# A change to a kernel

A Trainium2 kernel in Tile for eight cores. Each change is traced through the code before it is run; then its result is given, and at the end why.

## The inputs

From the reference program:

~~~python
kernel_name = 'mk_macaron_d1_jaxref_r2_a7ff87'
~~~

The reference program's inputs, by name, type and shape, before any split over the cores:

~~~text
L0_attn_x: bfloat16 [1, 4096, 1024]
L0_attn_W_in: bfloat16 [2048, 1024]
L0_attn_conv_w: bfloat16 [1024, 4]
L0_attn_conv_b: bfloat16 [1024]
L0_attn_W_xproj: bfloat16 [96, 1024]
L0_attn_W_dt: bfloat16 [1024, 64]
L0_attn_b_dt: bfloat16 [1024]
L0_attn_A_log: bfloat16 [1024, 16]
L0_attn_Dskip: bfloat16 [1024]
L0_attn_W_out: bfloat16 [1024, 1024]
L0_ffn_weight: bfloat16 [1024, 1024]
L0_ffn_bias: bfloat16 [1024]
~~~

## The kernel

This version passes the check below. Lines that stand in the diff are not repeated here, as marked.

~~~python
# ... lines 1 to 12 stand in the diff
ALU = mybir.AluOpType
AF = mybir.ActivationFunctionType
AX = mybir.AxisListType
P = 128
D = 1024
KB = D // P
NST = 16
NCH = 4
CT = 1024
GROUP = [list(range(8))]
LN_EPS = 1e-5
W_EPS = 1e-10
# ... lines 25 to 30 stand in the diff
        "L0_attn_W_dt": (ch, None),
        "L0_attn_b_dt": (ch,),
        "L0_attn_A_log": (ch, None),
        "L0_attn_Dskip": (ch,),
    }
def kernel(tc, ins, outs):
    nc = tc.nc
    ins = {k: v[tuple(slice(None) for _ in v.shape)] for k, v in ins.items()}
    outs = [o[tuple(slice(None) for _ in o.shape)] for o in outs]
    pid = nc.sync.partition_id()
# ... lines 41 to 84 stand in the diff
            if w == 1:
# ... lines 86 to 402 stand in the diff
~~~

## The check

Each version is built for the chip and then run in the instruction-level simulator with its race detector on. The run must end, and the outputs must be finite and agree with the reference within bounds. A version can fail by a data race, a semaphore race, a deadlock, NaN or inf, wrong values, a read of memory that it has not written, or a refusal by the build. The simulator fills memory that was never written with NaN and refuses most reads of bytes that still belong to an earlier tile. Tile gives a tile its slot at its first write; tiles of one tag take their slots in the order in which the code first writes them, while other ready work may be reordered; a deadlock over slots is found when the kernel is built.

## Change 1, to the kernel above

~~~diff
--- before.py
+++ after.py
@@ -1,12 +1,8 @@
+from contextlib import ExitStack
 import concourse.bass as bass
 import concourse.tile as tile
 from concourse import mybir
 from concourse.masks import make_identity
-from concourse.kernels.custom_comms.mesh import (
-    tile_mesh_allgather_device,
-    tile_mesh_reducescatter_device,
-    tile_mesh_alltoall_device,
-)
 F32 = mybir.dt.float32
 BF16 = mybir.dt.bfloat16
 F16 = mybir.dt.float16
@@ -25,6 +21,9 @@
 def input_shard_spec():
     ch = ("core_a", "core_b", "hbm")
     return {
+        "L0_attn_W_in": (None, ch),
+        "L0_attn_W_out": (None, ch),
+        "L0_ffn_weight": (None, ch),
         "L0_attn_conv_w": (ch, None),
         "L0_attn_conv_b": (ch,),
         "L0_attn_W_xproj": (None, ch),
@@ -41,44 +40,130 @@
     x_d = ins["L0_attn_x"].rearrange("a t d -> (a t) d")
     out_d = outs[0].rearrange("a t d -> (a t) d")
     bc_d = [nc.dram_tensor(f"bc_scratch{c}", [96, CT], F16) for c in range(NCH)]
-    from contextlib import ExitStack
     with ExitStack() as es:
         const = es.enter_context(tc.tile_pool(name="const", bufs=1))
         work = es.enter_context(tc.tile_pool(name="work", bufs=2))
         stage = es.enter_context(tc.tile_pool(name="stage", bufs=4))
         scanp = es.enter_context(tc.tile_pool(name="scanp", bufs=3))
-        bcp = es.enter_context(tc.tile_pool(name="bcp", bufs=4))
-        psw = es.enter_context(tc.tile_pool(name="psw", bufs=6, space=bass.MemoryType.PSUM))
+        bcp = es.enter_context(tc.tile_pool(name="bcp", bufs=2))
+        psw = es.enter_context(tc.tile_pool(name="psw", bufs=2, space=bass.MemoryType.PSUM))
         psy = es.enter_context(tc.tile_pool(name="psy", bufs=1, space=bass.MemoryType.PSUM))
-        flip = [0]
-        def evac(out, in_):
-            flip[0] ^= 1
-            if flip[0]:
-                nc.scalar.copy(out, in_)
-            else:
-                nc.vector.tensor_copy(out, in_)
-        xt = []
-        t0 = stage.tile([P, D], BF16, name="xt", bufs=4)
-        nc.sync.dma_start(t0[:], x_d[bass.ds(pid * P, P), :])
-        xt.append(t0)
-        wfs = [bcp.tile([P, 4, D], BF16, name=f"wf{i}", tag="bc") for i in range(2)]
-        w_d = ins["L0_ffn_weight"].rearrange("(b p) i -> p b i", p=P)
-        for b in range(0, KB, 2):
-            nc.sync.dma_start(wfs[b // 4][:, b % 4 : b % 4 + 2, :], w_d[:, b : b + 2, :])
+        es.enter_context(tc.manual_schedule())
+        def bank(tag, shape=(P, 512), dtp=F32):
+            return psw.tile(list(shape), dtp, name="ps_" + tag, tag=tag)
+        open_now = [0]
+        def collective(shared_outs, body, shared_ins=(), sems=1, stream=None, gap=1):
+            while open_now[0]:
+                yield
+            open_now[0] = 1
+            with tc.collective(
+                replica_groups=GROUP, shared_outs=shared_outs, shared_ins=list(shared_ins), sems=sems, stream=stream
+            ) as cc:
+                for _ in range(gap):
+                    yield
+                body(cc)
+            open_now[0] = 0
+            yield
+        def a2a(out, in_, out_sync=None):
+            def body(cc):
+                inc = cc.remote_dma_broadcast_einops(
+                    out, in_, remote_sem=cc.sems[0], rearrange="R P S F -> S P R F"
+                )
+                cc.wait_inc(cc.sems[0], inc, acquire=[out])
+            return collective([out], body)
+        def allgather(out, in_, stream=None):
+            def body(cc):
+                inc = cc.remote_dma_broadcast_einops(
+                    out, in_, remote_sem=cc.sems[0], repeat="R P F -> S P R F"
+                )
+                cc.wait_inc(cc.sems[0], inc, acquire=[out])
+            return collective([out], body, stream=stream)
+        def drain(*gens):
+            for g in gens:
+                for _ in g:
+                    pass
+        wfn = const.tile([P, KB, P], BF16, name="wfn")
+        nc.sync.dma_start(wfn[:], ins["L0_ffn_weight"].rearrange("(b p) i -> p b i", p=P))
+        xt = [stage.tile([P, D], BF16, name="xt") for _ in range(NCH)]
+        nc.sync.dma_start(xt[0][:], x_d[bass.ds(pid * P, P), :])
+        winn = bcp.tile([P, 2 * KB, P], BF16, name="winn", tag="bb")
+        w_in = ins["L0_attn_W_in"].rearrange("(b p) i -> p b i", p=P)
+        nc.sync.dma_start(winn[:, 0:KB, :], w_in[:, 0:KB, :])
+        nc.sync.dma_start(winn[:, KB:, :], w_in[:, KB:, :])
+        won = bcp.tile([P, KB, P], BF16, name="won", tag="cc")
+        nc.sync.dma_start(won[:], ins["L0_attn_W_out"].rearrange("(b p) i -> p b i", p=P))
         for c in range(1, NCH):
-            t = stage.tile([P, D], BF16, name="xt", bufs=4)
-            nc.sync.dma_start(t[:], x_d[bass.ds(pid * P + c * CT, P), :])
-            xt.append(t)
+            nc.sync.dma_start(xt[c][:], x_d[bass.ds(pid * P + c * CT, P), :])
         ident = const.tile([P, P], BF16, name="ident")
         make_identity(nc, ident[:])
-        ident16 = const.tile([P, P], F16, name="ident16")
-        nc.vector.tensor_copy(ident16[:], ident[:])
-        nident = const.tile([P, P], BF16, name="nident")
-        nc.vector.tensor_scalar_mul(nident[:], ident[:], -1.0)
         ones = const.tile([P, P], F32, name="ones")
         nc.vector.memset(ones[:], 1.0)
         mhalf = const.tile([P, 1], F32, name="mhalf")
         nc.vector.memset(mhalf[:], -0.5)
+        ident16 = const.tile([P, P], F16, name="ident16")
+        nc.vector.tensor_copy(ident16[:], ident[:])
+        acc = const.tile([P, 1], F32, name="acc")
+        nc.vector.tensor_reduce(acc[:], wfn[:], axis=AX.XY, op=ALU.add, apply_absolute_value=True)
+        accs = const.tile([P, 8, 1], F32, name="accs")
+        drain(allgather(accs[:], acc[:]))
+        def norm(halves, scale_ap, name, dtp, tag):
+            st = work.tile([P, 2, 6], F32, name="st")
+            for h in range(2):
+                nc.vector.bn_stats(st[:, h, :], halves[h])
+            mv = work.tile([P, 2], F32, name="mv")
+            nc.vector.bn_aggr(mv[:], st[:])
+            rs = work.tile([P, 1], F32, name="rs")
+            nc.vector.tensor_scalar(rs[:], mv[:, 1:2], LN_EPS, None, ALU.add)
+            nc.gpsimd.tensor_tensor(rs[:], rs[:], mhalf[:], ALU.pow)
+            yield
+            if scale_ap is not None:
+                nc.vector.tensor_scalar(rs[:], rs[:], scale_ap, None, ALU.mult)
+            xn = work.tile([P, D], dtp, name="xn", bufs=1)
+            for h in range(2):
+                nc.vector.tensor_scalar(
+                    xn[:, h * 512 : h * 512 + 512], halves[h], mv[:, 0:1], rs[:], ALU.subtract, ALU.mult
+                )
+            yield
+            pt = bank(tag, (P, KB, P), dtp)
+            idt = ident if dtp == BF16 else ident16
+            for j in range(KB):
+                nc.tensor.transpose(pt[:, j, :], xn[:, j * P : j * P + P], idt[:])
+            yield
+            xnT = work.tile([P, KB, P], dtp, name=name)
+            nc.scalar.copy(xnT[:], pt[:])
+            return xnT
+        wfT = const.tile([P, KB, D], BF16, name="wfT")
+        winu = const.tile([P, KB, D], BF16, name="winu")
+        winz = const.tile([P, KB, D], BF16, name="winz")
+        woutT = const.tile([P, KB, D], BF16, name="woutT")
+        def transpose_shard(src, name, bufs=1):
+            pt = bank("pb", (P, KB, P), BF16)
+            for j in range(KB):
+                nc.tensor.transpose(pt[:, j, :], src[:, j, :], ident[:])
+            sh_t = work.tile([P, D], BF16, name=name, tag="wsh")
+            nc.scalar.copy(sh_t[:], pt[:].rearrange("p b i -> p (b i)"))
+            return sh_t
+        accp = bank("pc")
+        nc.tensor.matmul(accp[:, :8], ones[:], accs[:, :, 0], start=True, stop=True)
+        tot = const.tile([P, 1], F32, name="tot")
+        nc.vector.tensor_reduce(tot[:], accp[:, :8], axis=AX.X, op=ALU.add)
+        th = const.tile([P, 1], F32, name="th")
+        nc.vector.tensor_scalar(th[:], tot[:], 1.0 / (D * D), W_EPS, ALU.mult, ALU.add)
+        nth = const.tile([P, 1], F32, name="nth")
+        nc.vector.tensor_scalar_mul(nth[:], th[:], -0.5)
+        nc.vector.tensor_scalar_mul(th[:], th[:], 0.5)
+        tern = work.tile([P, KB, P], BF16, name="tern", tag="xnT")
+        tl = work.tile([P, KB, P], BF16, name="tl", tag="x1nT")
+        nc.vector.tensor_scalar(tl[:], wfn[:], nth[:], None, ALU.is_lt)
+        for h in range(2):
+            sl = slice(h * 4, h * 4 + 4)
+            nc.vector.scalar_tensor_tensor(tern[:, sl, :], wfn[:, sl, :], th[:, 0:1], tl[:, sl, :], ALU.is_gt, ALU.subtract)
+        sh = const.tile([P, 1], F32, name="sh")
+        nc.vector.tensor_scalar_mul(sh[:], tot[:], 0.5 / (D * D))
+        wsh = transpose_shard(tern, "wsh")
+        drain(allgather(wfT[:], wsh[:], stream="w"))
+        wsh = transpose_shard(winn[:, 0:KB, :], "wsh")
+        drain(allgather(winu[:], wsh[:], stream="w"))
         def load_col(name, key, w=1):
             raw = const.tile([P, w], BF16, name=name + "_r")
             src = ins[key]
@@ -86,317 +171,311 @@
                 src = src.unsqueeze(1)
             nc.scalar.dma_start(raw[:], src)
             f = const.tile([P, w], F32, name=name)
-            nc.vector.tensor_copy(f[:], raw[:])
-            return f
-        cw = load_col("cw", "L0_attn_conv_w", 4)
-        cb = load_col("cb", "L0_attn_conv_b")
-        bdt = load_col("bdt", "L0_attn_b_dt")
-        alog = load_col("alog", "L0_attn_A_log", NST)
-        dsk = load_col("dsk", "L0_attn_Dskip")
-        amat = const.tile([P, NST], F32, name="amat")
-        nc.scalar.activation(amat[:], alog[:], AF.Exp)
-        nc.vector.tensor_scalar_mul(amat[:], amat[:], -1.0)
-        cdiag = const.tile([P, 4, P], BF16, name="cdiag")
-        for k in range(4):
-            nc.vector.tensor_scalar_mul(cdiag[:, k, :], ident[:], cw[:, k : k + 1])
-        ddiag = const.tile([P, P], BF16, name="ddiag")
-        nc.vector.tensor_scalar_mul(ddiag[:], ident[:], dsk[:, 0:1])
+            return raw, f
+        biasr = const.tile([P, D], BF16, name="biasr")
+        nc.vector.memset(biasr[:], 0.0)
+        nc.scalar.dma_start(biasr[0:1, :], ins["L0_ffn_bias"].unsqueeze(0))
+        e0 = const.tile([P, P], BF16, name="e0")
+        nc.vector.memset(e0[:], 0.0)
+        nc.vector.memset(e0[0:1, :], 0.5)
+        cols = {}
+        for name, key, w in (
+            ("cw", "L0_attn_conv_w", 4), ("cb", "L0_attn_conv_b", 1), ("bdt", "L0_attn_b_dt", 1),
+            ("alog", "L0_attn_A_log", NST), ("dsk", "L0_attn_Dskip", 1),
+        ):
+            cols[name] = load_col(name, key, w)
         wxn = const.tile([96, P], BF16, name="wxn")
         nc.scalar.dma_start(wxn[:], ins["L0_attn_W_xproj"])
         wdn = const.tile([P, 64], BF16, name="wdn")
         nc.scalar.dma_start(wdn[:], ins["L0_attn_W_dt"])
-        biasr = const.tile([P, D], BF16, name="biasr")
-        nc.gpsimd.memset(biasr[:], 0.0)
-        nc.scalar.dma_start(biasr[0:1, :], ins["L0_ffn_bias"].unsqueeze(0))
-        e0 = const.tile([P, P], BF16, name="e0")
-        nc.vector.memset(e0[:], 0.0)
-        nc.vector.memset(e0[0:1, :], 0.5)
-        acc = const.tile([P, KB], F32, name="acc")
-        for b in range(KB):
-            if b % 2 == 0:
-                junk = work.tile([P, D], BF16, name="junk", tag="o", bufs=1)
-                nc.scalar.activation(junk[:], wfs[b // 4][:, b % 4, :], AF.Abs, accum_out=acc[:, b : b + 1])
-            else:
-                nc.vector.tensor_reduce(
-                    acc[:, b : b + 1], wfs[b // 4][:, b % 4, :], axis=AX.X, op=ALU.add, apply_absolute_value=True
-                )
-        accp = psw.tile([P, 512], F32, name="pw")
-        nc.tensor.matmul(accp[:, :KB], ones[:], acc[:], start=True, stop=True)
-        tot = const.tile([P, 1], F32, name="tot")
-        nc.vector.tensor_reduce(tot[:], accp[:, :KB], axis=AX.X, op=ALU.add)
-        sh = const.tile([P, 1], F32, name="sh")
-        nc.vector.tensor_scalar_mul(sh[:], tot[:], 0.5 / (D * D))
-        th = const.tile([P, 1], F32, name="th")
-        nc.vector.tensor_scalar(th[:], tot[:], 1.0 / (D * D), W_EPS, ALU.mult, ALU.add)
-        nc.vector.tensor_scalar_mul(th[:], th[:], 0.5)
-        nth = const.tile([P, 1], F32, name="nth")
-        nc.vector.tensor_scalar_mul(nth[:], th[:], -1.0)
-        wfT = const.tile([P, KB, D], BF16, name="wfT")
-        for b in range(KB):
-            g = work.tile([P, D], BF16, name="tg", tag="xnT")
-            nc.vector.tensor_scalar(g[:], wfs[b // 4][:, b % 4, :], th[:], None, ALU.is_gt)
-            l = work.tile([P, D], BF16, name="tl", tag="x1nT")
-            nc.vector.tensor_scalar(l[:], wfs[b // 4][:, b % 4, :], nth[:], None, ALU.is_lt)
-            for h in range(2):
-                pt = psw.tile([P, 4, P], F32, name="pw")
-                for j in range(4):
-                    ib = h * 4 + j
-                    nc.tensor.matmul(pt[:, j, :], g[:, ib * P : ib * P + P], ident[:], start=True, stop=False)
-                    nc.tensor.matmul(pt[:, j, :], l[:, ib * P : ib * P + P], nident[:], start=False, stop=True)
-                evac(wfT[:, h * 4 : h * 4 + 4, b * P : b * P + P], pt[:])
-        winT = const.tile([P, KB, 2 * D], BF16, name="winT")
-        woutT = const.tile([P, KB, D], BF16, name="woutT")
-        def load_wT(dst, src, b0, nb):
-            for bq in range(b0, b0 + nb, 4):
-                nat = bcp.tile([P, 4, D], BF16, name="nat", tag="bc")
-                nc.sync.dma_start(
-                    nat[:], src[bq * P : bq * P + 4 * P, :].rearrange("(b p) i -> p b i", p=P)
-                )
-                for i in range(4):
-                    b = bq + i
-                    pt = psw.tile([P, KB, P], BF16, name="pw")
-                    for j in range(KB):
-                        nc.tensor.transpose(pt[:, j, :], nat[:, i, j * P : j * P + P], ident[:])
-                    evac(dst[:, :, b * P : b * P + P], pt[:])
-        def small_w():
-            pt = psw.tile([P, P], BF16, name="pw")
+        wxT = const.tile([P, 96], BF16, name="wxT")
+        wdT = const.tile([96, P], BF16, name="wdT")
+        amat = const.tile([P, NST], F32, name="amat")
+        cdiag = const.tile([P, 4, P], BF16, name="cdiag")
+        ddiag = const.tile([P, P], BF16, name="ddiag")
+        cw, cb, bdt, alog, dsk = (cols[k][1] for k in ("cw", "cb", "bdt", "alog", "dsk"))
+        def small_consts():
+            for raw, f in cols.values():
+                nc.vector.tensor_copy(f[:], raw[:])
+            nc.scalar.activation(amat[:], alog[:], AF.Exp)
+            nc.vector.tensor_scalar_mul(amat[:], amat[:], -1.0)
+            for k in range(4):
+                nc.vector.tensor_scalar_mul(cdiag[:, k, :], ident[:], cw[:, k : k + 1])
+            nc.vector.tensor_scalar_mul(ddiag[:], ident[:], dsk[:, 0:1])
+            pt = bank("pb", (P, P), BF16)
             nc.tensor.transpose(pt[:, :96], wxn[:], ident[:96, :96])
-            wxT = const.tile([P, 96], BF16, name="wxT")
             nc.scalar.copy(wxT[:], pt[:, :96])
-            pt2 = psw.tile([P, P], BF16, name="pw")
+            pt2 = bank("pb", (P, P), BF16)
             nc.tensor.transpose(pt2[:64, :], wdn[:], ident[:])
-            wdT = const.tile([96, P], BF16, name="wdT")
             nc.vector.memset(wdT[:], 0.0)
             nc.scalar.copy(wdT[:64, :], pt2[:64, :])
-            return wxT, wdT
-        def norm(halves, scale_ap, name, dtp):
-            st = work.tile([P, 2, 6], F32, name="st")
-            for h in range(2):
-                nc.vector.bn_stats(st[:, h, :], halves[h])
-            mv = work.tile([P, 2], F32, name="mv")
-            nc.vector.bn_aggr(mv[:], st[:])
-            rs = work.tile([P, 1], F32, name="rs")
-            nc.vector.tensor_scalar(rs[:], mv[:, 1:2], LN_EPS, None, ALU.add)
-            nc.gpsimd.tensor_tensor(rs[:], rs[:], mhalf[:], ALU.pow)
-            if scale_ap is not None:
-                nc.vector.tensor_scalar(rs[:], rs[:], scale_ap, None, ALU.mult)
-            xn = work.tile([P, D], dtp, name="xn", bufs=1)
-            for h in range(2):
-                nc.vector.tensor_scalar(
-                    xn[:, h * 512 : h * 512 + 512], halves[h], mv[:, 0:1], rs[:], ALU.subtract, ALU.mult
-                )
-            pt = psw.tile([P, KB, P], dtp, name="pw")
-            idt = ident if dtp == BF16 else ident16
-            for j in range(KB):
-                nc.tensor.transpose(pt[:, j, :], xn[:, j * P : j * P + P], idt[:])
-            xnT = work.tile([P, KB, P], dtp, name=name)
-            nc.scalar.copy(xnT[:], pt[:])
-            return xnT
         def halves_of(t):
             return [t[:, 0:512], t[:, 512:1024]]
-        def ffn(src, xnT, dst, after=None):
-            pss = []
-            for h in range(2):
-                sl = slice(h * 512, h * 512 + 512)
-                ps = psw.tile([P, 512], F32, name="pw")
-                nc.tensor.matmul(ps[:], e0[:], biasr[:, sl], start=True, stop=False)
-                nc.tensor.matmul(ps[:], ident[:], src[:, sl], start=False, stop=False)
+        def ffn_half(src, xnT, h, tag):
+            sl = slice(h * 512, h * 512 + 512)
+            ps = bank(tag)
+            nc.tensor.matmul(ps[:], e0[:], biasr[:, sl], start=True, stop=False)
+            nc.tensor.matmul(ps[:], ident[:], src[:, sl], start=False, stop=False)
+            for k in range(KB):
+                nc.tensor.matmul(ps[:], xnT[:, k, :], wfT[:, k, sl], start=False, stop=(k == KB - 1))
+            return ps
+        x1nTs, ubufs, zTs, ucs, dts, dtus, yps = {}, {}, {}, {}, {}, {}, {}
+        def proj_half(w, x1nT, h, tag):
+            ps = bank(tag, (P, 4, P))
+            for j in range(4):
+                ob = h * 4 + j
                 for k in range(KB):
-                    nc.tensor.matmul(ps[:], xnT[:, k, :], wfT[:, k, sl], start=False, stop=(k == KB - 1))
-                nc.scalar.copy(dst[:, sl], ps[:])
-                pss.append(ps[:])
-                if after is not None:
-                    after(h)
-            return pss
-        x1s, x1nTs, ubufs, zTs, ucs, dts, dtus = {}, {}, {}, {}, {}, {}, {}
+                    nc.tensor.matmul(
+                        ps[:, j, :], w[:, k, ob * P : ob * P + P], x1nT[:, k, :], start=(k == 0), stop=(k == KB - 1)
+                    )
+            return ps
         def stage_a(c):
-            xnT = norm(halves_of(xt[c]), sh[:, 0:1], "xnT", BF16)
-            x1 = stage.tile([P, D], BF16, name="x1")
-            pss = ffn(xt[c], xnT, x1)
-            x1s[c] = x1
-            x1nT = norm(pss, None, "x1nT", F16)
+            x1 = xt[c]
+            xnT = yield from norm(halves_of(x1), sh[:, 0:1], "xnT", BF16, "pa")
+            yield
+            pss = [ffn_half(x1, xnT, 0, "pa")]
+            yield
+            pss.append(ffn_half(x1, xnT, 1, "pa"))
+            nc.scalar.copy(x1[:, 0:512], pss[0][:])
+            yield
+            nc.scalar.copy(x1[:, 512:1024], pss[1][:])
+            x1nT = yield from norm([p[:] for p in pss], None, "x1nT", F16, "pa")
             x1nTs[c] = x1nT
             yield
             uT = work.tile([P, KB, P], F16, name="uT", bufs=1)
-            for h in range(2):
-                ps = psw.tile([P, 4, P], F32, name="pw")
-                for j in range(4):
-                    ob = h * 4 + j
-                    for k in range(KB):
-                        nc.tensor.matmul(
-                            ps[:, j, :], winT[:, k, ob * P : ob * P + P], x1nT[:, k, :],
-                            start=(k == 0), stop=(k == KB - 1),
-                        )
-                nc.scalar.copy(uT[:, h * 4 : h * 4 + 4, :], ps[:])
-                yield
+            p0 = proj_half(winu, x1nT, 0, "pa")
+            yield
+            p1 = proj_half(winu, x1nT, 1, "pa")
+            nc.scalar.copy(uT[:, 0:4, :], p0[:])
+            yield
+            nc.scalar.copy(uT[:, 4:8, :], p1[:])
             ub = work.tile([P, 16 + CT], F16, name="ub")
             ubufs[c] = ub
-            tile_mesh_alltoall_device(
-                tc, ub[:, 16:].rearrange("p (r f) -> p r f", r=8), uT[:], replica_groups=GROUP
-            )
-            yield
-        def stage_b(c):
+            yield from a2a(ub[:, 16:].rearrange("p (r f) -> p r f", r=8), uT[:])
+        zps = {}
+        def stage_z(c, fin=True):
+            zps[c] = [proj_half(winz, x1nTs[c], 0, "pc")]
+            yield
+            zps[c].append(proj_half(winz, x1nTs[c], 1, "pc"))
+            yield
+            if fin:
+                silu_z(c)
+                yield
+        def silu_z(c):
+            zT = stage.tile([P, KB, P], F16, name="zT", bufs=3)
+            zTs[c] = zT
+            for h in range(2):
+                nc.scalar.activation(zT[:, h * 4 : h * 4 + 4, :], zps[c][h][:], AF.Silu)
+        def stage_b(c, with_z=True):
             ub = ubufs[c]
             if c == 0:
-                nc.gpsimd.memset(ub[:, 0:16], 0.0)
+                nc.vector.memset(ub[:, 0:16], 0.0)
             else:
                 nc.vector.tensor_copy(ub[:, 0:16], ubufs[c - 1][:, CT : CT + 16])
-            uc = work.tile([P, CT], F16, name="uc")
-            ucs[c] = uc
-            for h in range(2):
-                ps = psw.tile([P, 512], F32, name="pw")
+            pcv = []
+            for h in range(2):
+                ps = bank("pb")
                 for k in range(4):
                     o = 13 + k + h * 512
                     nc.tensor.matmul(ps[:], cdiag[:, k, :], ub[:, o : o + 512], start=(k == 0), stop=(k == 3))
-                nc.scalar.activation(uc[:, h * 512 : h * 512 + 512], ps[:], AF.Silu, bias=cb[:, 0:1])
+                pcv.append(ps)
+            if with_z:
+                yield from stage_z(c, False)
+            else:
+                yield
+            uc = work.tile([P, CT], F16, name="uc")
+            ucs[c] = uc
+            for h in range(2):
+                nc.scalar.activation(uc[:, h * 512 : h * 512 + 512], pcv[h][:], AF.Silu, bias=cb[:, 0:1])
+            if with_z:
+                silu_z(c)
+            yield
+            pxs = []
+            for h in range(2):
+                ps = bank("pb")
+                nc.tensor.matmul(ps[:96, :], wxT[:], uc[:, h * 512 : h * 512 + 512], start=True, stop=True)
+                pxs.append(ps)
+            yield
             pr = work.tile([96, CT], F16, name="pr", bufs=1)
             for h in range(2):
-                ps = psw.tile([P, 512], F32, name="pw")
-                nc.tensor.matmul(ps[:96, :], wxT[:], uc[:, h * 512 : h * 512 + 512], start=True, stop=True)
-                nc.scalar.copy(pr[:, h * 512 : h * 512 + 512], ps[:96, :])
+                nc.scalar.copy(pr[:, h * 512 : h * 512 + 512], pxs[h][:96, :])
             shd = work.tile([12, CT], F16, name="shd", bufs=1)
-            tile_mesh_reducescatter_device(tc, shd[:], pr[:], "R (S p) f -> S p f", replica_groups=GROUP)
+            def rs_body(cc):
+                inc = cc.remote_dma_broadcast_einops(
+                    shd[:], pr[:], remote_sem=cc.sems[0], reduce="R (S p) f -> S p f", op=ALU.add
+                )
+                cc.wait_inc(cc.sems[0], inc, acquire=[shd[:]], acquire_for_writing=[pr[:]])
+            yield from collective([shd[:]], rs_body, shared_ins=[pr[:]])
             xd = work.tile([96, CT], F16, name="xd", bufs=1)
             bcd = bc_d[c][:, :]
-            with tc.collective(replica_groups=GROUP, shared_outs=[xd[:], bcd], sems=2) as cc:
+            def ag_body(cc):
                 s0, s1 = cc.sems
                 i0 = cc.remote_dma_broadcast_einops(xd[:], shd[:], remote_sem=s0, repeat="R p f -> S (R p) f")
                 i1 = cc.remote_dma_broadcast_einops(bcd, shd[:], remote_sem=s1, repeat="R p f -> S (R p) f")
                 cc.wait_inc(s0, i0, acquire=[xd[:]])
                 cc.wait_inc(s1, i1, acquire=[bcd])
-            yield
-            x1nT = x1nTs[c]
-            zT = stage.tile([P, KB, P], F16, name="zT", bufs=3)
-            zTs[c] = zT
-            for h in range(2):
-                ps = psw.tile([P, 4, P], F32, name="pw")
-                for j in range(4):
-                    ob = KB + h * 4 + j
-                    for k in range(KB):
-                        nc.tensor.matmul(
-                            ps[:, j, :], winT[:, k, ob * P : ob * P + P], x1nT[:, k, :],
-                            start=(k == 0), stop=(k == KB - 1),
-                        )
-                nc.scalar.activation(zT[:, h * 4 : h * 4 + 4, :], ps[:], AF.Silu)
-                yield
+            yield from collective([xd[:], bcd], ag_body, sems=2)
+            yield
             dt = work.tile([P, CT], F32, name="dt")
             dts[c] = dt
-            for h in range(2):
-                sl = slice(h * 512, h * 512 + 512)
-                ps = psw.tile([P, 512], F32, name="pw")
-                nc.tensor.matmul(ps[:], wdT[:], xd[:, sl], start=True, stop=True)
-                nc.scalar.activation(dt[:, sl], ps[:], AF.Softplus, bias=bdt[:, 0:1])
+            pds = []
+            for h in range(2):
+                ps = bank("pb")
+                nc.tensor.matmul(ps[:], wdT[:], xd[:, h * 512 : h * 512 + 512], start=True, stop=True)
+                pds.append(ps)
+            yield
+            for h in range(2):
+                nc.scalar.activation(dt[:, h * 512 : h * 512 + 512], pds[h][:], AF.Softplus, bias=bdt[:, 0:1])
+            yield
             dtu = work.tile([P, CT], BF16, name="dtu")
             nc.vector.tensor_tensor(dtu[:], uc[:], dt[:], ALU.mult)
             dtus[c] = dtu
             yield
-        hstate = {}
-        yps = {}
-        def stage_s(c):
-            dt, dtu, uc = dts[c], dtus[c], ucs[c]
-            py = psy.tile([P, CT], F32, name="py")
-            yps[c] = py
-            hs = work.tile([P, NST], F32, name="hs")
-            hstate[c] = hs
-            for h in range(2):
-                nc.tensor.matmul(py[:, h * 512 : h * 512 + 512], ddiag[:], uc[:, h * 512 : h * 512 + 512], start=True, stop=False)
-            bbs, ccs, das, bs = {}, {}, {}, {}
-            def pre(n):
-                if n >= NST:
-                    return
-                if n % 4 == 0:
-                    bb = bcp.tile([P, 4, CT], F16, name="bb", tag="bc")
-                    nc.sync.dma_start(bb[:], bc_d[c][64 + n : 68 + n, :].partition_broadcast(P))
-                    cc = bcp.tile([P, 4, CT], F16, name="cc", tag="bc")
-                    nc.sync.dma_start(cc[:], bc_d[c][80 + n : 84 + n, :].partition_broadcast(P))
-                    bbs[n // 4], ccs[n // 4] = bb, cc
-                da = scanp.tile([P, CT], F32, name="da")
-                nc.scalar.activation(da[:], dt[:], AF.Exp, scale=amat[:, n : n + 1])
-                das[n] = da
-                b = scanp.tile([P, CT], BF16, name="b", bufs=4)
-                eng = nc.gpsimd if n % 8 in (2, 4, 7) else nc.vector
-                eng.tensor_tensor(b[:], dtu[:], bbs[n // 4][:, n % 4, :], ALU.mult)
-                bs[n] = b
-            pre(0)
-            pre(1)
-            for n in range(NST):
-                pre(n + 2)
-                hh = scanp.tile([P, CT], BF16, name="hh")
-                init = 0.0 if c == 0 else hstate[c - 1][:, n : n + 1]
-                nc.vector.tensor_tensor_scan(hh[:], das[n][:], bs[n][:], init, ALU.mult, ALU.add)
-                if c < NCH - 1:
-                    nc.gpsimd.tensor_copy(hs[:, n : n + 1], hh[:, CT - 1 : CT])
-                hc = scanp.tile([P, CT], BF16, name="hc")
-                nc.gpsimd.tensor_tensor(hc[:], hh[:], ccs[n // 4][:, n % 4, :], ALU.mult)
-                for h in range(2):
-                    sl = slice(h * 512, h * 512 + 512)
-                    nc.tensor.matmul(py[:, sl], ident[:], hc[:, sl], start=False, stop=(n == NST - 1))
-                yield
         def stage_c(c):
             py = yps[c]
-            yT = work.tile([P, CT], BF16, name="yT", tag="yT", bufs=1)
+            yT = work.tile([P, CT], BF16, name="yT", bufs=1)
             for h in range(2):
                 nc.scalar.copy(yT[:, h * 512 : h * 512 + 512], py[:, h * 512 : h * 512 + 512])
-            yr = work.tile([P, 8, P], BF16, name="yr", tag="yr", bufs=1)
-            tile_mesh_alltoall_device(
-                tc, yr[:], yT[:].rearrange("p (s f) -> p s f", s=8), replica_groups=GROUP
-            )
-            yield
-            yg = work.tile([P, 8, P], BF16, name="yg", tag="yg", bufs=1)
+            yr = work.tile([P, 8, P], BF16, name="yr", bufs=1)
+            yield from a2a(yr[:], yT[:].rearrange("p (s f) -> p s f", s=8))
+            yg = work.tile([P, 8, P], BF16, name="yg", bufs=1)
             nc.vector.tensor_tensor(yg[:], yr[:], zTs[c][:], ALU.mult)
-            x2 = work.tile([P, D], BF16, name="x2", tag="x2", bufs=1)
+            yield
+            x2 = work.tile([P, D], BF16, name="x2", bufs=1)
+            pss = []
             for h in range(2):
                 sl = slice(h * 512, h * 512 + 512)
-                ps = psw.tile([P, 512], F32, name="pw")
-                nc.tensor.matmul(ps[:], ident[:], x1s[c][:, sl], start=True, stop=False)
+                ps = bank("pc")
+                nc.tensor.matmul(ps[:], ident[:], xt[c][:, sl], start=True, stop=False)
                 for k in range(KB):
                     nc.tensor.matmul(ps[:], yg[:, k, :], woutT[:, k, sl], start=False, stop=(k == KB - 1))
-                nc.scalar.copy(x2[:, sl], ps[:])
-            yield
-            xnT = norm(halves_of(x2), sh[:, 0:1], "xnT", BF16)
-            yield
-            o = work.tile([P, D], BF16, name="o", tag="o", bufs=1)
-            def send(h):
+                pss.append(ps)
+                if h == 1:
+                    nc.scalar.copy(x2[:, 0:512], pss[0][:])
+                yield
+            nc.scalar.copy(x2[:, 512:1024], pss[1][:])
+            xnT = yield from norm(halves_of(x2), sh[:, 0:1], "xnT", BF16, "pc")
+            yield
+            o = work.tile([P, D], BF16, name="o", bufs=1)
+            p0 = ffn_half(x2, xnT, 0, "pc")
+            yield
+            p1 = ffn_half(x2, xnT, 1, "pc")
+            nc.scalar.copy(o[:, 0:512], p0[:])
+            yield
+            nc.scalar.copy(o[:, 512:1024], p1[:])
+            for h in range(2):
                 sl = slice(h * 512, h * 512 + 512)
-                og = bcp.tile([P, 8, 512], BF16, name="og", tag="bc")
-                tile_mesh_allgather_device(tc, og[:], o[:, sl], "R P F -> S P R F", replica_groups=GROUP)
+                og = work.tile([P, 8, 512], BF16, name="og", bufs=1)
+                yield from allgather(og[:], o[:, sl])
                 nc.sync.dma_start(
                     out_d[c * CT : c * CT + CT, sl].rearrange("(r p) f -> p r f", p=P), og[:]
                 )
-            ffn(x2, xnT, o, send)
-            yield
-        def drain(*gens):
+        bbs, ccs, das, bs, hcs, hstate = {}, {}, {}, {}, {}, {}
+        NG = NCH * NST
+        def load_bb(q):
+            if q >= NG // 4:
+                return
+            c, n = q // 4, q % 4 * 4
+            bb = bcp.tile([P, 4, CT], F16, name="bb", tag="bb")
+            nc.sync.dma_start(bb[:], bc_d[c][64 + n : 68 + n, :].partition_broadcast(P))
+            bbs[q] = bb
+        def load_cc(q):
+            if q >= NG // 4:
+                return
+            c, n = q // 4, q % 4 * 4
+            cc = bcp.tile([P, 4, CT], F16, name="cc", tag="cc")
+            nc.sync.dma_start(cc[:], bc_d[c][80 + n : 84 + n, :].partition_broadcast(P))
+            ccs[q] = cc
+        def pre(g):
+            if g >= NG:
+                return
+            c, n = g // NST, g % NST
+            da = scanp.tile([P, CT], F32, name="da", bufs=4)
+            nc.scalar.activation(da[:], dts[c][:], AF.Exp, scale=amat[:, n : n + 1])
+            das[g] = da
+            b = scanp.tile([P, CT], BF16, name="b", bufs=4)
+            eng = nc.gpsimd if n % 8 in (2, 4, 7) else nc.vector
+            eng.tensor_tensor(b[:], dtus[c][:], bbs[g // 4][:, n % 4, :], ALU.mult)
+            bs[g] = b
+        def scan(g):
+            c, n = g // NST, g % NST
+            if n == 0:
+                hstate[c] = work.tile([P, NST], F32, name="hs")
+            hh = scanp.tile([P, CT], BF16, name="hh")
+            init = 0.0 if c == 0 else hstate[c - 1][:, n : n + 1]
+            nc.vector.tensor_tensor_scan(hh[:], das.pop(g)[:], bs.pop(g)[:], init, ALU.mult, ALU.add)
+            hc = scanp.tile([P, CT], BF16, name="hc", bufs=4)
+            nc.gpsimd.tensor_tensor(hc[:], hh[:], ccs[g // 4][:, n % 4, :], ALU.mult)
+            if c < NCH - 1:
+                nc.gpsimd.tensor_copy(hstate[c][:, n : n + 1], hh[:, CT - 1 : CT])
+            hcs[g] = hc
+        def ysum(g):
+            c, n = g // NST, g % NST
+            if n == 0:
+                py = psy.tile([P, CT], F32, name="py")
+                yps[c] = py
+                for h in range(2):
+                    sl = slice(h * 512, h * 512 + 512)
+                    nc.tensor.matmul(py[:, sl], ddiag[:], ucs[c][:, sl], start=True, stop=False)
+            hc = hcs.pop(g)
+            for h in range(2):
+                sl = slice(h * 512, h * 512 + 512)
+                nc.tensor.matmul(yps[c][:, sl], ident[:], hc[:, sl], start=False, stop=(n == NST - 1))
+        def seq(*gens):
             for g in gens:
-                for _ in g:
-                    pass
-        def interleave(main, sides):
-            sides = list(sides)
-            i = 0
-            for _ in main:
-                while sides:
-                    g = sides[i % len(sides)]
-                    if next(g, StopIteration) is StopIteration:
-                        sides.remove(g)
-                        continue
-                    i += 1
-                    break
-            drain(*sides)
-        ga = {c: stage_a(c) for c in range(NCH)}
-        gb = {c: stage_b(c) for c in range(NCH)}
-        gc = {c: stage_c(c) for c in range(NCH)}
-        load_wT(winT, ins["L0_attn_W_in"], 0, KB)
-        wxT, wdT = small_w()
-        drain(ga[0])
-        load_wT(winT, ins["L0_attn_W_in"], KB, KB)
-        drain(gb[0])
-        load_wT(woutT, ins["L0_attn_W_out"], 0, KB)
-        drain(ga[1])
-        for c in range(NCH):
-            if c + 1 < NCH:
-                drain(gb[c + 1])
-            if c >= 1:
-                drain(gc[c - 1])
-            if c + 2 < NCH:
-                drain(ga[c + 2])
-            drain(stage_s(c))
-        drain(gc[NCH - 1])
+                yield from g
+        def step(gens):
+            for g in list(gens):
+                if next(g, StopIteration) is StopIteration:
+                    gens.remove(g)
+        small_consts()
+        drain(stage_a(0))
+        b0 = stage_b(0, with_z=False)
+        a1 = stage_a(1)
+        for _ in range(4):
+            next(b0)
+        live = [b0, a1]
+        rest = []
+        def weights_late():
+            w1 = transpose_shard(winn[:, KB:, :], "wsh")
+            w2 = transpose_shard(won, "wsh")
+            yield
+            yield from allgather(winz[:], w1[:], stream="w")
+            yield from allgather(woutT[:], w2[:], stream="w")
+        while b0 in live:
+            step(live)
+        load_bb(0)
+        load_cc(0)
+        pre(0)
+        pre(1)
+        sides = live
+        wl = weights_late()
+        for g in range(NG + 2):
+            c, n = g // NST, g % NST
+            if n % 4 == 2 and g < NG:
+                load_bb(g // 4 + 1)
+            if n % 4 == 0 and g < NG:
+                load_cc(g // 4 + 1)
+            pre(g + 2)
+            if g < NG:
+                scan(g)
+            if g >= 2:
+                ysum(g - 2)
+            if c == 0:
+                if n == 0:
+                    sides = [seq(a1, stage_a(2)), wl]
+                if n == 5:
+                    sides.insert(0, seq(stage_z(0), stage_b(1)))
+                if n < 6:
+                    step(sides)
+            elif c < NCH and n == 0:
+                if c + 1 < NCH:
+                    sides.insert(0, stage_b(c + 1))
+                if c + 2 < NCH:
+                    sides.append(stage_a(c + 2))
+            if n == 1 and c >= 1:
+                sides.append(stage_c(c - 1))
+            step(sides)
+            if c < NCH and n == 13:
+                drain(*[s for s in sides[:1]]) if c + 1 < NCH else None
+        drain(*sides)
~~~

### Trace

1. The hunks in order.
   - Imports: the three mesh helpers go and `ExitStack` moves up.
   - Shard spec: `W_in`, `W_out` and `ffn_weight` become column shards.
   - Pools: `bcp` goes from 4 to 2 buffers but gains two tags, `bb` and `cc`. `psw` goes from 6 buffers of one tag to 2 each of `pa`, `pb`, `pc`. `manual_schedule` is entered.
   - Collectives: local `a2a`, `allgather` and a `collective` generator with the flag `open_now`.
   - Weights: a sharded ternary with allgathers into `wfT`, `winu`, `winz`, `woutT`. New tags include `wfn`, `wsh`, `accs`.
   - Stages: split by more yields. `x1` is folded into `xt`, `da` and `hc` have 4 buffers, and `og` moves to `work`.
   - Main loop: one loop over `g` in 0..65 with `load_bb`, `load_cc`, `pre`, `scan`, `ysum` and `step(sides)`.

2. Are the sharded weights laid out right? `winn` is [128, 16, 128] from a [2048, 128] shard. `transpose_shard` puts the local input index on partitions and output `j*128+p` on the free axis. `"R P F -> S P R F"` then puts rank R at `wfT[:, R, :]`, so input index R*128+p meets `wfT[:, k, sl]`. `winu` takes blocks 0..7 and `winz` takes 8..15, and `proj_half` uses `ob` 0..7 in each. The layout holds.

3. Does the threshold keep its value? `acc` sums |w| over the shard and `accs` holds 8 columns. The ones-matmul gives column sums, and the reduce over 8 gives the total. `nth` is -0.5 times the mean before `th` is halved in place. `(w > th) - (w < nth)` matches the old pair of matmuls. Values agree.

4. PSUM: three tags times 2 banks is 6. `py` is [128, 1024] fp32, which is 4 KiB or 2 banks. The sum is 8 of 8, and every `bank()` shape is 2 KiB. It fits exactly.

5. SBUF: does the new set fit? Bytes per partition, slots included, with small tiles rounded to 32:
   - `const`: four weights at 16384 give 65536. `wfn` 2048 and `biasr` 2048. `cdiag` 1024. `ones` 512. `ident`, `ident16`, `e0`, `ddiag`, `wxn`, `wdT` at 256 give 1536. `wxT` 192 and `wdn` 128. `amat` 64. The five raw and fp32 columns 352. `mhalf`, `acc`, `accs`, `tot`, `th`, `nth`, `sh` 224. Total 73664.
   - `work`, two slots: `xnT`, `x1nT`, `wsh`, `uc`, `dtu` at 4096 give 20480. `dt` 8192. `ub` 4160. `hs` 128. `st`, `mv`, `rs` 256.
   - `work`, one slot: `xn`, `uT`, `pr`, `shd`, `xd`, `yT`, `yr`, `yg`, `x2`, `o` at 2048 give 20480. `og` 8192. The `work` total is 61888.
   - `stage`: `xt` 8192 and `zT` 6144 give 14336.
   - `scanp`: `da` 16384, `b` 8192, `hh` 6144, `hc` 8192 give 38912.
   - `bcp`: `bb` 16384 and `cc` 16384 give 32768.

   The sum is 221568 bytes, or 216.4 KiB.

6. Against which limit? The Trainium skill's SBUF page gives 224 KiB active per partition, less 16 KiB of DMA-descriptor scratch. That leaves 208 KiB, or 212992 bytes, so the new set is over by 8576 bytes.

   The printed old kernel makes a cross-check. Its main changes to the new one are `wsh` +4096, `og` in `work` +8192, `wfn` +2048, `da` +4096, `hc` +2048 and `x1` -8192, a net of about +12 KiB. The old sum is then about 209500, under 212992 by about 3.4 KiB. Growth of 12 KiB does not go into that room.

   Could any slots be shared? All pools are entered on one `ExitStack` and stay open to the end, and slots are per tag, so nothing is returned between phases. This is a refusal for space unless the scratch is not reserved.

7. Can `drain(sides[:1])` at n == 13 spin on `open_now`? Count for c = 0.
   - At g=0, `sides` holds `seq(a1, stage_a(2))` and `wl`, with two steps per trip. By g=2 both late allgathers have bodies, and a1's a2a opens on the second step. Its body is at g=3.
   - At g=5, `seq(stage_z(0), stage_b(1))` is inserted first: z0 and z1 at g=5, silu at g=6, conv at g=7, second z at g=8, silu at g=9, `px` at g=10, reduce-scatter opened at g=11, body at g=12, allgather opened at g=13.
   - At g=13, stage_a(2) also reaches its a2a and finds the flag set by the generator about to be drained. The drain runs that body and clears the flag.

   No spin on this trip.

8. Does each `load_cc` follow the write of its scratch? `if n % 4 == 0 and g < NG: load_cc(g // 4 + 1)` gives, at g=12, q=4, so c=1 and rows 80..83 of `bc_d[1]`. By step 7 the allgather body for `bc_d[1]` is emitted only in the drain at g=13. Before the load at g=12, `sides[0]` has had 8 steps (two at g=5, six at g=6..11), and the body is its eleventh.

   So the DMA `nc.sync.dma_start(cc[:], bc_d[c][80 + n : 84 + n, :]...)` is traced before any write to `bc_d[1]`. Dependency tracking would order the collective after this read, not before it. The bytes are unwritten and read as NaN.

   `load_bb(4)` at g=14 comes after the drain and is in order. For c >= 1, `stage_b` is inserted at n=0, has 12 steps before n=12 and needs 8 for the body, so it is in order if the flag costs at most four.

9. Does `load_cc(1)` at g=0 block? `won` holds one `cc` slot and `cc(0)` the other. The transposes of `won` come in `weights_late` later in g=0, on TensorE, with `pb` banks already freed by ACT and `wsh` slots from drained gathers. Nothing there waits on the later SP queue, so no cycle appears. How `manual_schedule` places slots is not printed.

10. Is `x1` over `xt` safe? `nc.scalar.copy(x1[:, 0:512], ...)` follows both `ffn_half` calls in code and after norm's reads, so the tracked write-after-read holds. `stage_c` reads `xt[c]` later. The overwrite is closed.

11. Weighing. Two faults stand: the slots exceed the usable partition by 8576 bytes, and `load_cc(4)` reads `bc_d[1]` one trip before its gather. The space fault is met first, at build, on every schedule. If the builder granted more than 208 KiB, NaN from step 8 would follow in the run. The forecast is a refusal by the build for lack of SBUF.

Verdict before the run: the build refuses it (chance of passing: 5 in 100).

### Result

The version was refused by the build.

~~~text
ValueError: Not enough space for pool "bcp" with 32 kb per partition, max_allocated=0 in MemoryType.SB. There was 23.46875 kb per partition left
Pool allocated at kernel.py:56
~~~

## Trying a fix

Steps 5 and 6 found this. The message asks 32 kb for `bcp`, both tags' 32768 bytes, where 23.46875 kb remain: 8736 bytes short, against their 8576. A repair must free that much; step 8's early `load_cc(4)` needs moving too.

~~~diff
--- before.py
+++ after.py
@@ -83,5 +83,5 @@
                 for _ in g:
                     pass
-        wfn = const.tile([P, KB, P], BF16, name="wfn")
+        wfn = work.tile([P, KB, P], BF16, name="wfn", tag="o", bufs=1)
         nc.sync.dma_start(wfn[:], ins["L0_ffn_weight"].rearrange("(b p) i -> p b i", p=P))
         xt = [stage.tile([P, D], BF16, name="xt") for _ in range(NCH)]
@@ -119,5 +119,5 @@
             if scale_ap is not None:
                 nc.vector.tensor_scalar(rs[:], rs[:], scale_ap, None, ALU.mult)
-            xn = work.tile([P, D], dtp, name="xn", bufs=1)
+            xn = work.tile([P, D], dtp, name="xn")
             for h in range(2):
                 nc.vector.tensor_scalar(
@@ -334,10 +334,10 @@
         def stage_c(c):
             py = yps[c]
-            yT = work.tile([P, CT], BF16, name="yT", bufs=1)
+            yT = work.tile([P, CT], BF16, name="yT", tag="yT", bufs=1)
             for h in range(2):
                 nc.scalar.copy(yT[:, h * 512 : h * 512 + 512], py[:, h * 512 : h * 512 + 512])
             yr = work.tile([P, 8, P], BF16, name="yr", bufs=1)
             yield from a2a(yr[:], yT[:].rearrange("p (s f) -> p s f", s=8))
-            yg = work.tile([P, 8, P], BF16, name="yg", bufs=1)
+            yg = work.tile([P, 8, P], BF16, name="yg", tag="yT", bufs=1)
             nc.vector.tensor_tensor(yg[:], yr[:], zTs[c][:], ALU.mult)
             yield
@@ -357,5 +357,5 @@
             xnT = yield from norm(halves_of(x2), sh[:, 0:1], "xnT", BF16, "pc")
             yield
-            o = work.tile([P, D], BF16, name="o", bufs=1)
+            o = work.tile([P, D], BF16, name="o", tag="o", bufs=1)
             p0 = ffn_half(x2, xnT, 0, "pc")
             yield
@@ -391,8 +391,8 @@
                 return
             c, n = g // NST, g % NST
-            da = scanp.tile([P, CT], F32, name="da", bufs=4)
+            da = scanp.tile([P, CT], F32, name="da")
             nc.scalar.activation(da[:], dts[c][:], AF.Exp, scale=amat[:, n : n + 1])
             das[g] = da
-            b = scanp.tile([P, CT], BF16, name="b", bufs=4)
+            b = scanp.tile([P, CT], BF16, name="b")
             eng = nc.gpsimd if n % 8 in (2, 4, 7) else nc.vector
             eng.tensor_tensor(b[:], dtus[c][:], bbs[g // 4][:, n % 4, :], ALU.mult)
@@ -405,5 +405,5 @@
             init = 0.0 if c == 0 else hstate[c - 1][:, n : n + 1]
             nc.vector.tensor_tensor_scan(hh[:], das.pop(g)[:], bs.pop(g)[:], init, ALU.mult, ALU.add)
-            hc = scanp.tile([P, CT], BF16, name="hc", bufs=4)
+            hc = scanp.tile([P, CT], BF16, name="hc")
             nc.gpsimd.tensor_tensor(hc[:], hh[:], ccs[g // 4][:, n % 4, :], ALU.mult)
             if c < NCH - 1:
@@ -455,5 +455,4 @@
             if n % 4 == 2 and g < NG:
                 load_bb(g // 4 + 1)
-            if n % 4 == 0 and g < NG:
                 load_cc(g // 4 + 1)
             pre(g + 2)
~~~

`da` frees 4096 bytes; `b`, `hc`, `wfn` on `o` and `yg` on `yT` free 2048 each. A second `xn` slot, for two norms writing at g=23, takes 2048. The net 10240 covers 8736. Three `da`, `b` or `hc` tiles are live at most, so three slots serve. `load_cc` at n % 4 == 2 follows the drain and the transposes of `won`. Faults in the collectives held open across yields may still be hidden. Chance of passing: 66 in 100.

The patched version passed the check.

The pass confirms that the slots now fit. It does not test alone the second `xn` slot or the moved `load_cc`, and the patched version was not run on a chip. The patch cures the space fault with 1504 bytes over. It gives up the fourth `da` and `hc` slots that the change added, the fourth `b` slot, and overlap between `yT` and `yg`. Another place is `og`, 8192 bytes in `work`, which alone would not suffice.

## Why change 1 failed

All pools opened on one `ExitStack` hold their slots together, and their sum must stay within 208 KiB per partition, the limit from the Trainium skill's SBUF page. Before the change the sum was 209504 bytes, because the weights, the scan operands and `og` took turns in the four 8192-byte slots of one tag, `bc`. The build refuses the changed version, so no program exists and nothing reaches a chip.

The trace in hindsight. Steps 5 and 6 decided it: the pool sum in bytes against 208 KiB. Step 6 says "over by 8576 bytes", repeated in step 11; by the message it is 160 bytes more. The tile sum of 221568 recounts exactly from the printed shapes, and the 160 bytes are not located in the printed lines. Step 4's clause "every `bank()` shape is 2 KiB" is false: `bank("pb", (P, P), BF16)` in `small_consts` asks for 256 bytes. Its count of 8 of 8 banks still holds, since the slots of tag `pb` are sized by its 2 KiB tiles.

The result settles that the scratch is reserved, the condition left in step 6. It does not settle step 8, which was not run. Its count recounts: 8 steps precede the load at g=12, and the gather's body is the eleventh. In the patched version `load_cc(g // 4 + 1)` stands under `n % 4 == 2`, so `load_cc(4)` comes at g=14, after the drain at g=13. Step 9 left the slot rules of `manual_schedule` open; they remain so.

To carry over. When a rewrite adds tags, raises `bufs` or moves a tile from one pool's tag to another in a nearly full kernel, sum every tag's slots in bytes per partition against 208 KiB, since all pools opened on one `ExitStack` stay allocated together.
